# A change to a kernel

A Trainium2 kernel in raw Bass. Each change is traced through the code before it is run; then its result is given, and at the end why.

## The inputs

From the reference program:

~~~python
kernel_name = 'mk_gnn_resnorm_d2_gnn_r8_4d85a6'
~~~

The reference program's inputs, by name, type and shape:

~~~text
x: float32 [6250, 128]
src: int32 [200000]
dst: int32 [200000]
L0_gnn_W: float32 [128, 128]
L0_gnn_att: float32 [1, 4, 64]
L1_gnn_linA_w: float32 [3, 128, 256]
L1_gnn_linA_b: float32 [3, 128]
L1_gnn_linB_w: float32 [3, 1, 128]
L1_gnn_linB_b: float32 [3, 1]
L1_gnn_lin_w: float32 [3, 128, 256]
L1_gnn_lin_b: float32 [3, 128]
L1_gnn_gamma: float32 [2, 128]
L1_gnn_beta: float32 [2, 128]
L1_gnn_final_w: float32 [128, 128]
L1_gnn_final_b: float32 [128]
~~~

## The kernel

This version passes the check below. Parts that the changes do not touch are left out, as marked.

~~~python
from contextlib import ExitStack, contextmanager
import numpy as np
import concourse.bass as bass
from concourse import mybir
F32 = mybir.dt.float32
I32 = mybir.dt.int32
BF16 = mybir.dt.bfloat16
ALU = mybir.AluOpType
ACT = mybir.ActivationFunctionType
P = 128
T = 4
GE = P * T
W = 32
S = 3
H = 4
U = 8
NB = 125
BU = 5
BL = 2 * BU
CH = 250
LOOKAHEAD = 4
SLOPE = 0.2
EPS = 1e-5
BIG = 1e30
C_ID, C_A2, C_A1, C_LH, C_LP, C_B, C_AB = (P * n for n in range(7))
# ... lines 26 to 32 stand in the diff
PREP_WT = PREP_IDX + 4
PREP_WA = PREP_WT + 4
PREP_MORE = PREP_WA + 4
def reached(k0, off, n, done=None):
    if done is not None and not done["ahead"]:
        return False
    return not isinstance(k0, int) or k0 + off >= n
def node_steps(eng, turns, order, per=BU):
    def step(turn, off, new=True):
        for lag, stage in order:
            if reached(turn * per, off, lag) and (new or off < lag):
                stage(turn, off - lag)
    for turn in range(2):
        for off in range(per):
            step(turn, off)
    with eng.Fori(2, turns) as turn:
        for off in range(per):
            step(turn, off)
    for off in range(max(lag for lag, stage in order)):
        step(turns, off, new=False)
# ... lines 53 to 55 left out
def gnn_kernel(nc, x, src, dst, W0, att, linA_w, linA_b, linB_w, linB_b, lin_w, lin_b, gamma, beta, final_w, final_b,
# ... lines 57 to 63 left out
    NG = QP * CQ
# ... lines 65 to 71 left out
    AC = max(NA, N // NB * TW // 2)
# ... lines 73 to 80 left out
    A3 = nc.dram_tensor("mp_dst_rows", (NA, S * D), BF16, kind="Internal").ap()
    REL = nc.dram_tensor("rel_dst", (NG, GE), F32, kind="Internal").ap()
    MORE = nc.dram_tensor("more_windows", (1, NG), I32, kind="Internal").ap()
    BASE = nc.dram_tensor("window_base", (1, NG), I32, kind="Internal").ap()
    with ExitStack() as ctx:
        def sb(name, shape, dt=F32):
            return ctx.enter_context(nc.sbuf_tensor(name, shape, dt))
        def sem(name):
            return ctx.enter_context(nc.semaphore(name))
        PS = [ctx.enter_context(nc.psum_tensor(f"ps{n}", [P, 512], F32)) for n in range(8)]
        xT = sb("xT", [P, N])
        mh = sb("mh", [P, NA])
        acc = sb("acc", [P, 2, AC])
        hT = mh[:, 0:N]
        dstI = acc[0:QP, 0, 0:QW].bitcast(I32)
        srcI = acc[0:QP, 0, QW:2 * QW].bitcast(I32)
        dstF = acc[0:QP, 1, 0:QW]
        srcF = acc[0:QP, 1, QW:2 * QW]
        relF = mh[0:QP, 0:QW]
        idx_all = sb("idx_all", [P, (NG + LOOKAHEAD) * T], I32)
        rel_all = sb("rel_all", [P, NG * T])
# ... lines 102 to 116 left out
        ring = sb("ring", [P, 8, GE])
        relbc = ring[:, 0:4, :]
        selT = ring[:, 4:8, :]
        pen = sb("pen", [P, 2, GE])
        sel = sb("sel", [P, U, T * W])
        selw = sb("selw", [P, 4, T * W])
        selT16 = selT.bitcast(BF16)[:, :, 0:GE]
        awin = sb("awin", [S * W, 4, D], BF16)
        junk = sb("junk", [P, GE])
        weighted = sb("weighted", [P, 4, T * D])
        R = weighted[:, 0:2, :]
        ex = weighted[:, 2:4, :]
        mx = sb("mx", [P, 4, 2])
        sm = sb("sm", [P, 4, S, 2])
        sm16 = sb("sm16", [P, 4, S - 1, 2], BF16)
        rhs16 = sb("rhs16", [P, 2, S, 2 * H], BF16)
        dg = sb("dg", [P, 2, S, W], BF16)
# ... lines 134 to 140 left out
        logit = sb("logit", [P, 4, T])
        gate = sb("gate", [P, 4, T])
        flat = ring[:, :, :].rearrange("p a b -> p (a b)")
# ... lines 144 to 149 left out
        rows_all = acc[:, :, :].rearrange("p s n -> p (s n)")
        a3_all = acc[:, :, :].bitcast(BF16).rearrange("p s n -> p (s n)")
        si_all = weighted[:, :, :].rearrange("p a b -> p (a b)")[:, 0:NT * BU * H]
        yblk = atile[:, :, 0:NB]
        gblk = ring[:, 5:8, :].rearrange("p a b -> p (a b)")[:,
# ... lines 155 to 162 left out
        bmv = sb("bmv", [P, BU, 2])
        bsd = sb("bsd", [P, BU, 1])
        bnm = sb("bnm", [P, BU, 1])
        brs = sb("brs", [P, BU, 1])
        params = sb("params", [P, L, PW])
        cur = sb("cur", [P, PW])
        wraw = G[:, :, :].rearrange("p u c -> p (u c)")[:, 0:L * 4 * D].rearrange("p (l c) -> p l c", l=L)
        fwraw = G[:, :, :].rearrange("p u c -> p (u c)")[:, L * 4 * D:L * 4 * D + D]
        xall = G[:, :, :].rearrange("p u c -> p (u c)")[:, U * T * TW - NT * BU * D:U * T * TW] \
            .rearrange("p (b c) -> p b c", c=D)
        fwT = sb("fwT", [P, D])
        fbcol = sb("fbcol", [P, 1])
        dsel = sb("dsel", [P, H])
        WT = sb("WT", [P, D])
        rhs0 = sb("rhs0", [P, D + 2 * H])
# ... lines 178 to 183 stand in the diff
        pF = sb("pF", [P, 6])
        blkI = junk[:, 2 * P:3 * P].bitcast(I32)
        blkF = junk[:, 3 * P:4 * P]
        headrep = sb("headrep", [P, P], BF16)
        rep4 = sb("rep4", [H, P])
        dh = sb("dh", [P, H])
        dn = sb("dn", [P, W])
        dhc = sb("dhc", [P, H])
        epsc = sb("epsc", [P, 1])
        negbig = sb("negbig", [P, 1])
        bn = sb("bn", [P, 2])
        zeros = sb("zeros", [W, H])
        zeros16 = sb("zeros16", [W, S * D], BF16)
        pads_filled = sem("pads_filled")
        edges_loaded = sem("edges_loaded")
# ... lines 199 to 214 left out
        x_blk = sem("x_blk")
        xT_ps = sem("xT_ps")
        xT_saved = sem("xT_saved")
        xT_blk = sem("xT_blk")
        t0_ps = sem("t0_ps")
        tbl_made = sem("tbl_made")
        tbl_out = [sem(f"tbl_out{n}") for n in range(BU)]
        a_out = [sem(f"a_out{n}") for n in range(2)]
        si_out = sem("si_out")
        idx_ready = sem("idx_ready")
        waited = sem("waited")
        gathered = [sem(f"gathered{n}") for n in range(U)]
        win_in = [sem(f"win_in{n}") for n in range(4)]
        gat_sems = {name: sem(f"gat_{name}") for name in (
                    "selT sel pen sjT mx dg mxs ma hi r1 mid r2 e8s den den4 rhs e8 mnew dd mkept ex "
# ... lines 230 to 240 stand in the diff
        x_idx = sem("x_idx")
        x_rows = sem("x_rows")
        x_win = sem("x_win")
        x_shift = sem("x_shift")
        x_rel = sem("x_rel")
        x_free = sem("x_free")
        def one_by_one(sems, w):
            return dict(ahead=False, rows=lambda k, off: (x_rows, w * 64 + 64),
                                   window=lambda k, off: (x_win, w * 32 + 32), **sems)
        ln_blk = sem("ln_blk")
        ln_numT = sem("ln_numT")
        ln_den = sem("ln_den")
        ln_rden = sem("ln_rden")
        ln_gat = sem("ln_gat")
        ln_y = sem("ln_y")
# ... lines 256 to 292 left out
        def nodes(turn, off, per=BU):
            return bass.ds(turn * (per * NB) + off * NB, NB)
# ... lines 295 to 298 left out
        def row(turn, off, width, lo, n=D):
            return bass.ds(turn * (BL * width) + (off * width + lo), n)
        def chunk(turn, off):
            return bass.ds(turn * (BU * CH) + off * CH, CH)
        block = ctx.enter_context(nc.Block())
        def windows_before(eng, q):
            eng.wait_ge(x_total, L + 1)
            return eng.value_load(windows[0:1, bass.ds(q, 1)], min_val=0, max_val=MAXW)
        @contextmanager
        def extra_windows(eng, q):
            before = windows_before(eng, q)
            total = windows_before(eng, 1)
            with eng.If(total > 0):
                eng.wait_ge(x_counted, 1)
                eng.sem_inc(waited, 1)
                with eng.Fori(0, NG) as g:
                    count = eng.value_load(more[0:1, bass.ds(g, 1)], min_val=0, max_val=N // W)
                    earlier = eng.value_load(first[0:1, bass.ds(g, 1)], min_val=0, max_val=MAXW)
                    base = eng.value_load(base_sb[0:1, bass.ds(g, 1)], min_val=0, max_val=N - 1)
# ... lines 318 to 324 left out
        def _(sp):
# ... lines 326 to 332 left out
            with nc.allow_non_contiguous_dma(reason="columns of small weights"):
# ... lines 334 to 342 left out
                sp.dma_start(params[:, :, C_B:C_B + D],
                             linB_w.rearrange("l o k -> (o l) k").partition_broadcast(P)).then_inc(weights_loaded, 16)
                sp.dma_start(params[:, :, C_AB:C_AB + D], linA_b.partition_broadcast(P)).then_inc(weights_loaded, 16)
                sp.dma_start(params[:, :, C_BB:C_BB + 1], linB_b.partition_broadcast(P)).then_inc(weights_loaded, 16)
# ... lines 347 to 353 left out
            sp.dma_start(REL.rearrange("(q c) e -> q (c e)", c=CQ), relF).then_inc(rel_stored, 16)
# ... lines 355 to 359 left out
            with sp.Fori(0, NT) as it:
                for u in range(BU):
                    sp.wait_ge(tbl_made, it * (3 * BU) + (3 * u + 3))
                    sp.dma_start(T0[bass.ds(it * (NB * BU) + u * NB, NB), :],
                                 tbl[0:NB, u, 0:TW]).then_inc(tbl_out[u], 16)
                sp.dma_start(SI[bass.ds(it * (NB * BU * H), NB * BU * H), :]
                             .rearrange("(b n h) o -> n b (h o)", h=H, n=NB),
                             si_all[0:NB, bass.ds(it * (BU * H), BU * H)]
# ... lines 368 to 376 left out
            def gat_window(k0, off):
                base = sp.value_load(base_sb[0:1, bass.ds(k0 + off, 1)], min_val=0, max_val=N - 1)
                if reached(k0, off, 4):
                    sp.wait_ge(gat["rhs"], k0 + (off - 3))
                sp.dma_start(relbc[:, off % 4, :], REL[bass.ds(k0 + off, 1), :].rearrange("o e -> (o e)")
                             .partition_broadcast(P)).then_inc(win_in[off % 4], 16)
                sp.dma_start(sm[:, off % 4, 0, 0:1], SI[bass.ds(base * H, W * H), :]).then_inc(win_in[off % 4], 16)
# ... lines 384 to 389 left out
            with extra_windows(sp, 0) as at:
                sp.wait_ge(x_free, at.w + (at.q + 1))
                sp.sem_inc(waited, 1)
                sp.dma_start(relbc[:, 0, :], REL[bass.ds(at.g, 1), :].rearrange("o e -> (o e)")
                             .partition_broadcast(P)).then_inc(x_win, 16)
                sp.dma_start(sm[:, 0, 0, 0:1], SI[bass.ds(at.node * H, W * H), :]).then_inc(x_win, 16)
# ... lines 396 to 401 left out
            sp.wait_ge(gat["acc"], NG)
            node_steps(sp, NT // 2, ((0, load_x),), BL)
            with sp.Fori(0, L) as l:
                kl = l * NG
                km = kl + windows_before(sp, l)
                with sp.Fori(0, NT // 2) as it:
                    for half in range(2):
                        sp.wait_ge(l_rows, l * (NT * BU) + it * BL + (half * BU + BU))
                        sp.wait_ge(l_hrows, l * (NT * BU) + it * BL + (half * BU + BU))
                        sp.dma_start(T1[bass.ds(it * (NB * BL) + half * NB * BU, NB * BU), :]
                                     .rearrange("(b n) c -> n b c", n=NB),
                                     rows_all[0:NB, row(it, half * BU, TW, 0, BU * TW)]
                                     .rearrange("n (b c) -> n b c", c=TW)).then_inc(tbl_out[half], 16)
                with sp.Fori(0, NT // 2) as it:
                    for half in range(2):
                        sp.wait_ge(l_alo, l * (NT * BU) + it * BL + (half * BU + BU))
                        sp.dma_start(A3[bass.ds(it * (NB * BL) + half * NB * BU, NB * BU), :]
                                     .rearrange("(b n) c -> n b c", n=NB),
                                     a3_all[0:NB, row(it, half * BU, S * D, 0, BU * S * D)]
                                     .rearrange("n (b c) -> n b c", c=S * D)).then_inc(a_out[half], 16)
                for half in range(2):
                    sp.wait_ge(a_out[half], l * (8 * NT) + 8 * NT)
                sp.sem_inc(waited, 1)
                def window(k0, off):
# ... lines 426 to 433 stand in the diff
                for off in range(U):
                    window(0, off)
                with sp.Fori(1, NG // U) as turn:
                    k0 = turn * U
                    for off in range(U):
                        window(k0, off)
                with extra_windows(sp, l + 1) as at:
                    sp.wait_ge(x_free, at.w + (at.q + 1))
                    sp.sem_inc(waited, 1)
                    sp.dma_start(relbc[0:S * W, 0, :], REL[bass.ds(at.g, 1), :].rearrange("o e -> (o e)")
                                 .partition_broadcast(S * W)).then_inc(x_win, 16)
                    sp.dma_start(awin[:, 0, :],
                                 A3[bass.ds(at.node, W), :].rearrange("n (s d) -> (n s) d", s=S)).then_inc(x_win, 16)
            with sp.Fori(0, NT) as it:
                for u in range(BU):
                    sp.wait_ge(f_out, it * BU + (u + 1))
                    sp.dma_start(out[bass.ds(it * (NB * BU) + u * NB, NB), :],
# ... lines 451 to 454 left out
        def _(pool):
# ... lines 456 to 459 left out
            nc.gpsimd.memset(acc[:, :, :], 0.0).then_inc(acc_cleared, 1)
            nc.gpsimd.memset(mh[:, :], -BIG).then_inc(acc_cleared, 1)
            def gather(table, width, k0, off, before, freed):
# ... lines 463 to 467 left out
                for t in range(T):
                    pool.indirect_dma_start(
                        out=G[:, u, width * t:width * (t + 1)], out_offset=None, in_=table,
                        in_offset=bass.IndirectOffsetOnAxis(ap=idx[:, T * u + t:T * u + t + 1], axis=0),
                    ).then_inc(gathered[u], 16)
            def gather_extra(table, at):
                pool.wait_ge(x_idx, at.w + 1)
                pool.sem_inc(waited, 1)
                for t in range(T):
                    pool.indirect_dma_start(
                        out=G[:, 0, TW * t:TW * (t + 1)], out_offset=None, in_=table,
                        in_offset=bass.IndirectOffsetOnAxis(ap=xidx[:, t:t + 1], axis=0)).then_inc(x_rows, 16)
# ... lines 480 to 496 left out
            with pool.Fori(0, L) as l:
                kl = l * NG
                km = kl + windows_before(pool, l)
                for half in range(2):
                    pool.wait_ge(tbl_out[half], l * (8 * NT) + 24 * NT)
                for off in range(U):
                    gather(T1, TW, 0, off, kl + NG, None)
                with pool.Fori(1, NG // U) as turn:
                    k0 = turn * U
                    for off in range(U):
                        gather(T1, TW, k0, off, kl + k0 + NG, (mp["agg"], km + k0 + (off - U + 1)))
# ... lines 508 to 510 left out
        def _(act):
# ... lines 512 to 514 left out
            for l in range(L):
                act.wait_ge(weightsT_ps, l + 2)
                nc.scalar.copy(params[:, l, C_A2:C_A2 + 4 * D], PS[1 + l][:, :]).then_inc(weightsT_kept, 1)
            def table_xT(turn, off):
# ... lines 519 to 523 left out
                nc.scalar.copy(hblk[:, u, :], PS[u][:, 0:NB]).then_inc(xT_blk, 1)
            def table_save(turn, off):
                act.wait_ge(xT_blk, turn * BU + (off + 1))
                nc.scalar.copy(xT[:, nodes(turn, off)], hblk[:, off % BU, :]).then_inc(xT_saved, 1)
            node_steps(act, NT, ((1, table_xT), (2, table_save)))
            def copy_idx(k0, off):
                nc.scalar.copy(idx[:, T * (off % U):T * (off % U) + T],
                               idx_all[:, bass.ds(k0 * T + off * T, T)]).then_inc(idx_ready, 1)
# ... lines 532 to 534 left out
            def gat_pen(k0, off, done=gat):
                if reached(k0, off, 2, done):
                    act.wait_ge(done["mx"], k0 + (off - 1))
                act.wait_ge(done["selT"], k0 + (off + 1))
                nc.scalar.activation(pen[:, off % 2, :], selT16[:, off % 4, :], ACT.Identity, bias=negbig[:, 0:1],
                                     scale=BIG).then_inc(done["pen"], 1)
            def gat_den4(k0, off, done=gat):
# ... lines 542 to 544 left out
                nc.scalar.copy(den4[:, off % 2, :], PS[6 + off % 2][0:H, 0:W]).then_inc(done["den4"], 1)
            def gat_exp(k0, off, done=gat):
# ... lines 547 to 552 left out
                nc.scalar.activation(ex[:, off % 2, :].rearrange("p (s c) -> p s c", c=C),
                                     al[:, off % 2, 3, :].unsqueeze(2).to_broadcast([P, T * H, C]),
# ... lines 555 to 557 left out
            def gat_step(k0, off, new=True):
                if new:
# ... lines 560 to 563 left out
                if reached(k0, off, 2) and (new or off < 2):
# ... lines 565 to 573 left out
            for off in range(3):
                gat_step(NG, off, new=False)
            def copy_idx_extra(at):
                act.wait_ge(x_free, at.w + (at.q + 1))
                nc.scalar.copy(xidx[:, :], idx_all[:, bass.ds(at.g * T, T)]).then_inc(x_idx, 1)
# ... lines 579 to 582 left out
            def ln_block(turn, off):
# ... lines 584 to 586 left out
                nc.scalar.copy(gblk[:, off % BU, :, :], acc[:, :, nodes(turn, off, BL)]).then_inc(ln_blk, 1)
# ... lines 588 to 594 left out
            def ln_to_x1(turn, off):
                act.wait_ge(ln_x1T, turn * BL + (off + 1))
                nc.scalar.copy(xT[:, nodes(turn, off, BL)], PS[spare(off)][:, 0:NB]).then_inc(ln_x1, 1)
            def ln_to_h(turn, off):
                nc.scalar.copy(hT[:, nodes(turn, off, BL)], PS[spare(off)][:, 0:NB]).then_inc(ln_h, 1)
            act.wait_ge(gat["acc"], NG)
            node_steps(act, NT // 2, ((0, ln_block), (7, ln_sqrt), (10, ln_to_x1), (10, ln_to_h)), BL)
            with act.Fori(0, L) as l:
                kl = l * NG
                km = kl + windows_before(act, l)
# ... lines 605 to 607 left out
                def keep(turn, off):
                    act.wait_ge(l_blk, turn * BL + lb + (off + 1))
                    nc.scalar.copy(hT[:, nodes(turn, off, BL)], hblk[:, off % BU, :]).then_inc(l_kept, 1)
                def h_rows(turn, off):
                    n, u = turn * BL + lb, off % BU
                    act.wait_ge(l_tab_ps, n + (off + 1))
                    nc.scalar.copy(rows_all[0:NB, row(turn, off, TW, 0)], PS[u][0:NB, 0:D]).then_inc(l_hrows, 1)
                node_steps(act, NT // 2, ((3, h_rows), (1, keep)), BL)
                def idx_ahead(k0, off):
                    idx_slot_past(k0, off, 8 * kl + 8 * k0 + 8 * NG)
                    copy_idx(k0, off + LOOKAHEAD)
                for off in range(U - LOOKAHEAD):
                    idx_ahead(0, off)
                def a_high(turn, off):
                    act.wait_ge(l_a_ps, turn * BL + lb + (off + 1))
                    nc.scalar.copy(a3_all[0:NB, row(turn, off, S * D, 0)], PS[off % BU][0:NB, 0:D]).then_inc(l_ahi, 1)
                def a_middle(turn, off):
                    act.wait_ge(l_arem, turn * BL + lb + (off + 1))
                    nc.scalar.copy(a3_all[0:NB, row(turn, off, S * D, D)], atile[0:NB, off % BU, :]).then_inc(l_amid, 1)
                for half in range(2):
# ... lines 628 to 638 stand in the diff
                        gate_of(k0, off - 1)
                for off in range(U):
                    step(0, off)
                with act.Fori(1, NG // U) as turn:
                    k0 = turn * U
                    for off in range(U):
                        step(k0, off)
                step(NG, 0, new=False)
                with extra_windows(act, l + 1) as at:
                    copy_idx_extra(at)
                    gate_of(NG + at.n, 0, one_by_one(mp_sems, at.w))
                def relu(turn, off):
                    act.wait_ge(l_emb_ps, turn * BU + l * (CT * BU) + (off + 1))
                    nc.scalar.activation(hT[:, chunk(turn, off)], PS[off % BU][:, 0:CH], ACT.Relu,
                                         bias=cur[:, C_LB:C_LB + 1]).then_inc(l_emb, 1)
# ... lines 654 to 672 left out
        def _(dve):
            v = nc.vector
            v.memset(dstI, PADDST).then_inc(pads_filled, 1)
            v.memset(srcI, 0).then_inc(pads_filled, 1)
            done = [0]
            def then(ins):
                done[0] += 1
                ins.then_inc(prep, 1)
                dve.wait_ge(prep, done[0])
            dve.wait_ge(iotas_made, 2)
            then(v.tensor_copy(iotaF[:, :], iotaI))
            then(v.tensor_single_scalar(pI[:, 1:2], pI[:, 0:1], 2, ALU.arith_shift_right))
            then(v.tensor_single_scalar(pI[:, 2:3], pI[:, 0:1], H - 1, ALU.bitwise_and))
            then(v.tensor_single_scalar(pI[:, 3:4], pI[:, 0:1], 5, ALU.arith_shift_right))
            then(v.tensor_single_scalar(pI[:, 4:5], pI[:, 0:1], 43, ALU.mult))
            then(v.tensor_single_scalar(pI[:, 5:6], pI[:, 4:5], 7, ALU.arith_shift_right))
            then(v.tensor_copy(pF[:, :], pI[:, :]))
            then(v.tensor_single_scalar(blkI, iotaI[:, 0:P], 5, ALU.arith_shift_right))
# ... lines 691 to 696 stand in the diff
            then(v.tensor_scalar(dn[:, :], iotaF[:, 0:W], pF[:, 1:2], None, ALU.is_equal))
            then(v.tensor_scalar(dhc[:, :], iotaF[:, 0:H], pF[:, 3:4], None, ALU.is_equal))
            then(v.tensor_scalar(dsel[:, :], iotaF[:, 0:H], float(C), pF[:, 0:1], ALU.mult, ALU.is_equal))
            then(v.memset(epsc[:, :], EPS))
            then(v.memset(negbig[:, :], -BIG))
            then(v.memset(zeros[:, :], 0.0))
            then(v.memset(zeros16[:, :], 0.0))
            then(v.memset(bn[:, 0:1], 1.0))
            then(v.memset(bn[:, 1:2], 0.0))
            then(v.memset(params[:, L - 1, C_GA:C_BE + 1], 0.0))
            assert done[0] == PREP_CONST
            dve.wait_ge(edges_loaded, 64)
            then(v.tensor_copy(dstF, dstI))
            dst_g = dstF.rearrange("q (c e) -> q c e", c=CQ)
            then(v.tensor_reduce(moreF[0:QP, :], dst_g, mybir.AxisListType.X, ALU.min))
            then(v.tensor_single_scalar(baseF[0:QP, :], moreF[0:QP, :], float(N - 1), ALU.min))
            then(v.tensor_copy(baseI[0:QP, :], baseF[0:QP, :]))
            then(v.tensor_tensor(relF.rearrange("q (c e) -> q c e", c=CQ), dst_g,
                                 baseF[0:QP, :].unsqueeze(2).to_broadcast([QP, CQ, GE]), ALU.subtract))
# ... lines 716 to 718 left out
            for n, dest in enumerate((rel_all, idx_all)):
# ... lines 720 to 732 left out
            for l in range(L):
                then(v.tensor_copy(params[:, l, C_ID:C_ID + P], ident[:, :]))
# ... lines 735 to 742 left out
            def table_x(turn, off):
# ... lines 744 to 746 left out
                v.tensor_single_scalar(xblk[0:NB, u, :].unsqueeze(1), xall[0:NB, bass.ds(n + off, 1), :], 0.0,
                                       ALU.add).then_inc(x_blk, 1)
            def table_rows(turn, off):
# ... lines 750 to 754 left out
                v.tensor_single_scalar(tbl[0:NB, u, D:2 * D].rearrange("n (w h) -> n w h", h=H),
                                       PS[u][0:NB, P + D:P + D + H].unsqueeze(1).to_broadcast([NB, W, H]), 0.0,
                                       ALU.add).then_inc(tbl_made, 1)
                v.tensor_single_scalar(si_all[0:NB, bass.ds(n * H + off * H, H)], PS[u][0:NB,
# ... lines 759 to 772 left out
            def load_bases(k0, lo, hi):
                regs = base_regs[0:hi - lo]
                dve.load(regs, base_sb[0:1, bass.ds(k0 + lo, hi - lo)])
                for n, reg in enumerate(regs):
                    base[lo + n] = dve.snap(reg, min_val=0, max_val=N - 1)
            iotaW = iotaF[:, 0:W].unsqueeze(1).to_broadcast([P, T, W])
            def make_sel(k0, off, made):
                rel4 = rel_all[:, bass.ds(k0 * T + off * T, T)].unsqueeze(2).to_broadcast([P, T, W])
                v.tensor_tensor(sel[:, off % U, :].rearrange("p (t n) -> p t n", t=T), iotaW, rel4,
                                ALU.is_equal).then_inc(made, 1)
            def make_selT(k0, off, tile, rows, node, made):
                v.tensor_scalar(tile[0:rows, off % 4, :].rearrange("n (t p) -> n p t", t=T),
                                relbc[0:rows, off % 4, :].rearrange("n (p t) -> n p t", t=T),
                                node, None, ALU.is_equal).then_inc(made, 1)
            def gat_selT(k0, off, done=gat):
# ... lines 788 to 790 left out
                dve.wait_ge(*done["window"](k0, off))
                make_selT(k0, off, selT16, P, pF[:, 1:2], done["selT"])
            def gat_sel(k0, off, done=gat):
                if reached(k0, off, U, done):
                    dve.wait_ge(done["nd"], k0 + (off - U + 1))
                make_sel(k0, off, done["sel"])
# ... lines 797 to 830 left out
            def gat_rhs(k0, off, done=gat):
# ... lines 832 to 835 left out
                v.tensor_tensor(rhs16[:, off % 2, :, :].rearrange("p s (a h) -> p s a h", h=H),
                                dh[:, :].unsqueeze(1).unsqueeze(1).to_broadcast([P, S, 2, H]),
                                m.unsqueeze(3).to_broadcast([P, S, 2, H]), ALU.mult).then_inc(done["rhs"], 1)
                v.tensor_tensor(dg[:, off % 2, :, :], dn[:, :].unsqueeze(1).to_broadcast([P, S, W]),
                                m[:, :, 1:2].to_broadcast([P, S, W]), ALU.mult).then_inc(done["dg"], 1)
            def gat_e8s(k0, off, done=gat):
# ... lines 842 to 844 left out
                v.tensor_reduce(e8[:, off % 2, :, :],
                                PS[2 + off % 2][:, 0:T * S * 2 * H].rearrange("p (t s c) -> p t c s", t=T, s=S),
# ... lines 847 to 869 left out
            def gat_mnew(k0, off, done=gat):
                held["mrun"] = mh[:, bass.ds(base[off], W)]
# ... lines 872 to 893 left out
            def gat_tt(k0, off, done=gat):
                held["run"] = acc[:, :, bass.ds(base[off], W)]
# ... lines 896 to 900 left out
                if reached(k0, off, 1, done):
                    dve.wait_ge(done["acc"], k0 + off)
                v.tensor_tensor(t2[:, 1, :, :], nd, e[:, 1:2, :].to_broadcast([P, 2, W]),
                    ALU.mult).then_inc(done["tt"], 1)
                v.tensor_tensor(t2[:, 0, :, :], held["run"], e[:, 0:1, :].to_broadcast([P, 2, W]),
                                ALU.mult).then_inc(done["tt"], 1)
            def gat_acc(k0, off, done=gat):
                t2 = tt[:, off % 2, :, :].rearrange("p a (s n) -> p a s n", s=2)
                dve.wait_ge(done["tt"], 2 * k0 + (2 * off + 2))
                v.tensor_tensor(held["run"], t2[:, 0, :, :], t2[:, 1, :, :], ALU.add).then_inc(done["acc"], 1)
# ... lines 911 to 914 left out
            def gat_step(k0, off, new=True):
                for lag, stage in gat_order:
                    if reached(k0, off, lag) and (new or off < lag):
# ... lines 918 to 930 left out
            for off in range(5):
                gat_step(NG, off, new=False)
            def make_extra_sel(at, tile, rows, node, selT_done, sel_done, window):
                v.tensor_single_scalar(shift[:, :], iotaF[:, bass.ds(at.k + 1, 1)], float(W),
                    ALU.mult).then_inc(x_shift, 1)
                dve.wait_ge(x_shift, at.w + 1)
                v.tensor_scalar(xrel[:, :], rel_all[:, bass.ds(at.g * T, T)], shift[:, 0:1], None,
                                ALU.subtract).then_inc(x_rel, 1)
                dve.wait_ge(*window)
                v.tensor_scalar(tile[0:rows, 0, :].rearrange("n (t p) -> n p t", t=T),
                                relbc[0:rows, 0, :].rearrange("n (p t) -> n p t", t=T),
                                shift[0:rows, 0:1], node, ALU.subtract, ALU.is_equal).then_inc(selT_done, 1)
                dve.wait_ge(x_rel, at.w + 1)
                v.tensor_tensor(sel[:, 0, :].rearrange("p (t n) -> p t n", t=T), iotaW,
                                xrel[:, :].unsqueeze(2).to_broadcast([P, T, W]), ALU.is_equal).then_inc(sel_done, 1)
            dve.wait_ge(gat["acc"], NG)
# ... lines 947 to 952 left out
            with dve.If(total > 0):
                one, sums = R[32:33, 0, 0:NG], (junk[32:33, 0:NG], pen[32:33, 0, 0:NG])
                added(v.tensor_copy(one, more))
# ... lines 956 to 961 left out
                added(v.tensor_tensor(sums[1 - n], sums[n], one, ALU.subtract))
# ... lines 963 to 965 left out
            with extra_windows(dve, 0) as at:
# ... lines 967 to 969 left out
                make_extra_sel(at, selT16, P, pF[:, 1:2], now["selT"], now["sel"], now["window"](0, 0))
# ... lines 971 to 974 left out
                dve.wait_ge(now["acc"], k0 + 1)
# ... lines 976 to 989 left out
            def ln_divide(turn, off):
# ... lines 991 to 994 left out
                v.tensor_tensor(grows[0:NB, u, :].rearrange("n (h c) -> n h c", h=H),
                                PS[u][0:NB, 0:D].rearrange("n (h c) -> n h c", h=H),
                                dens[0:NB, u, 1, :].unsqueeze(2).to_broadcast([NB, H, C]), ALU.mult).then_inc(ln_gat, 1)
# ... lines 998 to 1028 left out
            with dve.Fori(0, L) as l:
                kl = l * NG
                km = kl + windows_before(dve, l)
                dve.wait_ge(l_bn, l * 4 + 1)
                v.tensor_copy(cur[:, :], params[:, bass.ds(l, 1), :].rearrange("p o c -> p (o c)")).then_inc(l_cur, 1)
# ... lines 1034 to 1055 left out
                def a_rest(turn, off):
                    n, u = turn * BL + lb, off % BU
                    if reached(turn * BL, off, BU):
                        dve.wait_ge(l_alo, n + (off - BU + 1))
                    dve.wait_ge(l_ahi, n + (off + 1))
                    v.tensor_tensor(atile[0:NB, u, :], PS[u][0:NB, 0:D], a3_all[0:NB, row(turn, off, S * D, 0)],
                                    ALU.subtract).then_inc(l_arem, 1)
                def a_low(turn, off):
                    dve.wait_ge(l_amid, turn * BL + lb + (off + 1))
                    v.tensor_tensor(a3_all[0:NB, row(turn, off, S * D, 2 * D)], atile[0:NB, off % BU, :],
                                    a3_all[0:NB, row(turn, off, S * D, D)], ALU.subtract).then_inc(l_alo, 1)
                dve.wait_ge(l_tab_ps, lb + NT * BU)
                dve.wait_ge(l_kept, lb + NT * BU)
                dve.sem_inc(waited, 1)
                node_steps(dve, NT // 2, ((5, a_low), (0, again), (3, a_rest)), BL)
                for half in range(2):
# ... lines 1072 to 1083 stand in the diff
                    if reached(k0, off, 2, done):
                        dve.wait_ge(done["logit"], km + k0 + (off - 1))
                    dve.wait_ge(done["hk"], km + k0 + (off + 1))
                    v.tensor_tensor(pen[:, off % 2, :].rearrange("p (t c) -> p t c", t=T),
                                    PS[off % 2][:, :].rearrange("p (t c) -> p t c", t=T),
                                    Grows[:, off % U, :, D:2 * D], ALU.add).then_inc(done["hidden"], 1)
                def mp_logit(k0, off, done=mp):
                    if reached(k0, off, 1, done):
                        dve.wait_ge(done["logit"], km + k0 + off)
                    if reached(k0, off, 4, done):
                        dve.wait_ge(done["gate"], km + k0 + (off - 3))
                    dve.wait_ge(done["hidden"], km + k0 + (off + 1))
                    for t in range(T):
                        v.scalar_tensor_tensor(junk[:, P * t:P * t + P], pen[:, off % 2, P * t:P * t + P], 0.0,
                                               cur[:, C_B:C_B + D], ALU.max, ALU.mult,
                                               accum_out=logit[:, off % 4, t:t + 1]).then_inc(
                                                   done["logit"] if t == T - 1 else done["part"], 1)
                def mp_C(k0, off, done=mp):
                    dve.wait_ge(done["gate"], km + k0 + (off + 1))
                    v.tensor_tensor(selw[:, off % 4, :].rearrange("p (t n) -> p t n", t=T),
                                    sel[:, off % U, :].rearrange("p (t n) -> p t n", t=T),
                                    gate[:, off % 4, :].unsqueeze(2).to_broadcast([P, T, W]),
                                    ALU.mult).then_inc(done["selw"], 1)
                def mp_E(k0, off, done=mp):
                    run = acc[:, 0, bass.ds(base[off], W)]
                    dve.wait_ge(done["agg"], km + k0 + (off + 1))
# ... lines 1110 to 1116 stand in the diff
                            stage(k0, off - lag)
                load_bases(0, 0, U)
                dve.wait_ge(l_clear, l + 1)
                for off in range(U):
                    step(0, off)
                with dve.Fori(1, NG // U) as turn:
                    k0 = turn * U
                    load_bases(k0, -U, U)
                    for off in range(U):
                        step(k0, off)
                load_bases(NG, -U, 0)
                for off in range(4):
                    step(NG, off, new=False)
                dve.wait_ge(mp["acc"], km + NG)
                dve.sem_inc(x_free, 1)
                with extra_windows(dve, l + 1) as at:
                    now, k0 = one_by_one(mp_sems, at.w), NG + at.n
                    dve.wait_ge(x_free, at.w + (at.q + 1))
                    base[0] = at.node
                    make_extra_sel(at, selT16, S * W, pF[0:S * W, 5:6], now["selT"], now["sel"], now["window"](0, 0))
                    for stage in (mp_hidden, mp_logit, mp_C, mp_E):
                        stage(k0, 0, now)
                    dve.wait_ge(now["acc"], km + k0 + 1)
                    dve.sem_inc(x_free, 1)
                def emb_stats(turn, off):
                    dve.wait_ge(l_emb, turn * BU + l * (CT * BU) + (off + 1))
                    v.bn_stats(stats[:, bass.ds(turn * BU + off, 1), :].rearrange("p o s -> p (o s)"),
# ... lines 1144 to 1187 left out
        def _(pe):
            mm, tr = nc.tensor.matmul, nc.tensor.transpose
            pe.wait_ge(prep, PREP_IDENT)
            pe.wait_ge(weights_loaded, 16 * NW)
            tr(PS[0][:, 0:D], rhs0[:, 0:D], ident[:, :])
            tr(PS[0][:, D:2 * D], fwraw, ident[:, :]).then_inc(weightsT_ps, 1)
            for l in range(L):
                for n, c in enumerate((D, 0, 2 * D, 3 * D)):
                    i = tr(PS[1 + l][:, n * D:n * D + D], wraw[:, l, c:c + D], ident[:, :])
                i.then_inc(weightsT_ps, 1)
            for n, lst in enumerate((relF, srcF)):
                pe.wait_ge(prep, (PREP_REL, PREP_SRC)[n])
                for t in range(T):
                    if n:
                        pe.wait_ge(prep, PREP_SRC + t + 1)
                    for c in range(CQ):
                        i = tr(PS[4 + t][:, P * c:P * c + QP],
                               lst[:, GE * c:GE * c + GE].rearrange("q (p t) -> q p t", t=T)[:, :, t],
                               ident[0:QP, 0:QP])
                    i.then_inc(edgesT_ps, 1)
            pe.wait_ge(prep, PREP_WT)
            mm(PS[0][:, 2 * D:2 * D + 2 * H], WT[:, :], ablk[:, :], start=True, stop=True).then_inc(wa_ps, 1)
            pe.wait_ge(prep, PREP_WA)
            pe.wait_ge(weightsT_kept, L)
            def table_turn(turn, off):
# ... lines 1213 to 1216 left out
                tr(PS[u][:, 0:NB], xblk[0:NB, u, :], ident[0:NB, 0:NB]).then_inc(xT_ps, 1)
            def table_gat(turn, off):
                n, u = turn * BU, off % BU
                pe.wait_ge(xT_blk, n + (off + 1))
                mm(PS[u][0:NB, P:P + D + 2 * H], hblk[:, u, :], rhs0[:, :], start=True, stop=True).then_inc(t0_ps, 1)
            node_steps(pe, NT, ((1, table_turn), (2, table_gat)))
            def gat_sjT(k0, off, done=gat):
# ... lines 1224 to 1226 left out
                for t in range(T):
                    i = tr(PS[off % 2][:, P * t:P * t + P], Grows[:, off % U, t, D:2 * D], ident[:, :])
                i.then_inc(done["sjT"], 1)
            def gat_e8(k0, off, done=gat):
# ... lines 1231 to 1234 left out
                pe.wait_ge(done["selT"], k0 + (off + 1))
                pe.wait_ge(done["rhs"], k0 + (off + 1))
                for t in range(T):
                    mm(PS[2 + b][:, S * 2 * H * t:S * 2 * H * t + S * 2 * H], selT16[:, off % 4, P * t:P * t + P],
                       rhs16[:, b, :, :].rearrange("p s c -> p (s c)"), start=True, stop=True)
                pe.wait_ge(done["dg"], k0 + (off + 1))
                for s in range(S):
                    i = mm(PS[2 + b][:, P:P + W], headrep[:, :], dg[:, b, s, :], start=(s == 0), stop=(s == S - 1))
                i.then_inc(done["e8"], 1)
            def gat_den(k0, off, done=gat):
# ... lines 1245 to 1247 left out
                pe.wait_ge(done["sel"], k0 + (off + 1))
                pe.wait_ge(done["ex"], k0 + (off + 1))
                for t in range(T):
                    i = mm(PS[6 + b][0:H, 0:W], ex[:, b, D * t:D * t + D:C], sel[:, off % U, W * t:W * t + W],
                           start=(t == 0), stop=(t == T - 1))
                i.then_inc(done["den"], 1)
            def gat_nd(k0, off, done=gat):
# ... lines 1255 to 1258 left out
                mm(PS[4 + b][:, W:2 * W], rep4[:, :], den4[:, b, :], start=True, stop=True)
                pe.wait_ge(done["R"], k0 + (off + 1))
                for t in range(T):
                    i = mm(PS[4 + b][:, 0:W], R[:, b, D * t:D * t + D], sel[:, off % U, W * t:W * t + W],
                           start=(t == 0), stop=(t == T - 1))
                i.then_inc(done["nd"], 1)
            def gat_step(k0, off, new=True):
                if new:
                    gat_sjT(k0, off)
                for lag, stage in ((3, gat_den), (4, gat_nd), (1, gat_e8)):
                    if reached(k0, off, lag) and (new or off < lag):
# ... lines 1270 to 1276 left out
            for off in range(4):
                gat_step(NG, off, new=False)
# ... lines 1279 to 1281 left out
            def ln_turn(turn, off):
# ... lines 1283 to 1286 left out
                tr(PS[u][0:NB, 0:D], gblk[:, u, 0, :], ident[:, :])
                mm(PS[u][0:NB, P:P + H], gblk[:, u, 1, :], dsel[:, :], start=True, stop=True).then_inc(ln_numT, 1)
            def ln_back(turn, off):
# ... lines 1290 to 1295 left out
                tr(PS[spare(off)][:, 0:NB], x1rows[0:NB, u, :], ident[0:NB, 0:NB]).then_inc(ln_x1T, 1)
            node_steps(pe, NT // 2, ((9, ln_back), (1, ln_turn)), BL)
            with pe.Fori(0, L) as l:
                kl = l * NG
                km = kl + windows_before(pe, l)
# ... lines 1301 to 1303 left out
                def table(turn, off):
                    n, u = turn * BL + lb, off % BU
                    if reached(turn * BL, off, BU):
                        pe.wait_ge(l_hrows, n + (off - BU + 1))
                    since = spare_since(off)
                    if reached(turn * BL, off, since):
                        pe.wait_ge(l_rows, n + (off - since + 1))
                    pe.wait_ge(l_blk, n + (off + 1))
                    mm(PS[spare(off)][0:NB, 0:D], hblk[:, u, :], cur[:, C_A2:C_A2 + D], start=True, stop=True)
                    tr(PS[u][0:NB, 0:D], hblk[:, u, :], ident[:, :]).then_inc(l_tab_ps, 1)
                node_steps(pe, NT // 2, ((1, table),), BL)
                def table_a(turn, off):
                    n, u = turn * BL + lb, off % BU
                    if reached(turn * BL, off, BU):
                        pe.wait_ge(l_arem, n + (off - BU + 1))
                    pe.wait_ge(l_ablk, n + (off + 1))
                    mm(PS[u][0:NB, 0:D], hblk[:, u, :], cur[:, C_A1:C_A1 + D], start=True,
                        stop=True).then_inc(l_a_ps, 1)
# ... lines 1322 to 1327 stand in the diff
                    pe.wait_ge(*done["window"](kl + k0, off))
                    pe.wait_ge(done["selT"], km + k0 + (off + 1))
                    for t in range(T):
                        i = mm(PS[off % 2][:, D * t:D * t + D], selT16[0:S * W, off % 4, P * t:P * t + P],
                               awin[:, off % 4, :], start=True, stop=True)
                    i.then_inc(done["hk"], 1)
                def mp_agg(k0, off, done=mp):
                    if reached(k0, off, 2, done):
                        pe.wait_ge(done["acc"], km + k0 + (off - 1))
                    pe.wait_ge(done["selw"], km + k0 + (off + 1))
                    for t in range(T):
                        i = mm(PS[2 + off % 2][:, 0:W], Grows[:, off % U, t, 0:D], selw[:, off % 4, W * t:W * t + W],
                               start=(t == 0), stop=(t == T - 1))
                    i.then_inc(done["agg"], 1)
                def step(k0, off, new=True):
# ... lines 1343 to 1348 stand in the diff
                with pe.Fori(1, NG // U) as turn:
                    k0 = turn * U
                    for off in range(U):
                        step(k0, off)
                for off in range(3):
                    step(NG, off, new=False)
                with extra_windows(pe, l + 1) as at:
                    for stage in (mp_hk, mp_agg):
                        stage(NG + at.n, 0, one_by_one(mp_sems, at.w))
                pe.wait_ge(mp["acc"], km + NG)
                pe.sem_inc(waited, 1)
                def emb(turn, off):
                    n, c = turn * BU + l * (CT * BU), chunk(turn, off)
                    if reached(turn * BU, off, BU):
                        pe.wait_ge(l_emb, n + (off - BU + 1))
                    mm(PS[off % BU][:, 0:CH], cur[:, C_LH:C_LH + D], hT[:, c], start=True, stop=False)
                    mm(PS[off % BU][:, 0:CH], cur[:, C_LP:C_LP + D], acc[:, 0, c], start=False,
                       stop=True).then_inc(l_emb_ps, 1)
                node_steps(pe, CT, ((0, emb),))
            def f_linear(turn, off):
# ... lines 1369 to 1371 left out
                mm(PS[spare(off)][:, 0:NB], fwT[:, :], hT[:, nodes(turn, off, BL)], start=True,
                    stop=True).then_inc(f_lin, 1)
            def f_turn(turn, off):
# ... lines 1375 to 1378 left out
                tr(PS[u][0:NB, 0:D], yblk[:, u, :], ident[:, :]).then_inc(f_yT, 1)
# ... lines 1380 to 1398 left out
~~~

## The check

Each version is built for the chip and then run in the instruction-level simulator with its race detector on. The run must end, and the outputs must be finite and agree with the reference within bounds. A version can fail by a data race, a semaphore race, a deadlock, NaN or inf, wrong values, a read of memory that it has not written, or a refusal by the build. The simulator fills memory that was never written with NaN and refuses most reads of bytes that still belong to an earlier tile.

## Change 1, to the kernel above

~~~diff
--- before.py
+++ after.py
@@ -26,7 +26,7 @@
 C_BB, C_LB, C_GA, C_BE = (P * 7 + n for n in range(4))
 PW = P * 7 + 4
 PREP_IDENT = 10
-PREP_CONST = PREP_IDENT + 13
+PREP_CONST = PREP_IDENT + 14
 PREP_REL = PREP_CONST + 5
 PREP_SRC = PREP_REL + 1
 PREP_IDX = PREP_SRC + 2 * T + 1
@@ -178,6 +178,7 @@
         acol = sb("acol", [P, 2])
         ablk = sb("ablk", [P, 2 * H])
         ident = sb("ident", [P, P])
+        ident16 = sb("ident16", [P, P], BF16)
         iotaI = junk[:, 0:IW].bitcast(I32)
         iotaF = sb("iotaF", [P, IW])
         pI = sb("pI", [P, 6], I32)
@@ -230,11 +231,11 @@
                     "ee R nd tt acc").split()}
         gat_sems["al"] = [sem(f"gat_al{n}") for n in range(4)]
         mp_sems = {name: sem(f"mp_{name}") for name in (
-                    "selT sel hk hidden part logit gate selw agg acc").split()}
+                    "selT sel rep hk hidden part logit gate selw agg acc").split()}
         gat = dict(ahead=True, rows=lambda k, off: (gathered[off % U], 8 * k + 64 * (off // U + 1)),
                               window=lambda k, off: (win_in[off % 4], 8 * k + 32 * (off // 4 + 1)), **gat_sems)
         mp = dict(ahead=True, rows=lambda k, off: (gathered[off % U], 8 * k + (8 * NG + 64 * (off // U + 1))),
-                             window=lambda k, off: (win_in[off % 4], 8 * k + (8 * NG + 32 * (off // 4 + 1))), **mp_sems)
+                             window=lambda k, off: (win_in[off % 4], 4 * k + (8 * NG + 16 * (off // 4 + 1))), **mp_sems)
         x_total = sem("x_total")
         x_counted = sem("x_counted")
         x_scan = sem("x_scan")
@@ -426,8 +427,6 @@
                     base = sp.value_load(base_sb[0:1, bass.ds(k0 + off, 1)], min_val=0, max_val=N - 1)
                     if reached(k0, off, 4):
                         sp.wait_ge(mp["hk"], km + k0 + (off - 3))
-                    sp.dma_start(relbc[0:S * W, off % 4, :], REL[bass.ds(k0 + off, 1), :].rearrange("o e -> (o e)")
-                                 .partition_broadcast(S * W)).then_inc(win_in[off % 4], 16)
                     sp.dma_start(awin[:, off % 4, :],
                                  A3[bass.ds(base, W), :].rearrange("n (s d) -> (n s) d",
                                      s=S)).then_inc(win_in[off % 4], 16)
@@ -628,11 +627,18 @@
                     act.wait_ge(tbl_out[half], l * (8 * NT) + 24 * NT)
                 act.sem_inc(waited, 1)
                 node_steps(act, NT // 2, ((2, a_high), (4, a_middle)), BL)
+                def mp_selT(k0, off, done=mp):
+                    if reached(k0, off, 4, done):
+                        act.wait_ge(done["hk"], km + k0 + (off - 3))
+                    act.wait_ge(done["rep"], km + k0 + (off + 1))
+                    nc.scalar.copy(selT16[0:S * W, off % 4, :], PS[4 + off % 2][0:S * W, :]).then_inc(done["selT"], 1)
                 def gate_of(k0, off, done=mp):
                     act.wait_ge(done["logit"], km + k0 + (off + 1))
                     nc.scalar.activation(gate[:, off % 4, :], logit[:, off % 4, :], ACT.Sigmoid,
                                          bias=cur[:, C_BB:C_BB + 1]).then_inc(done["gate"], 1)
                 def step(k0, off, new=True):
+                    if new:
+                        mp_selT(k0, off)
                     if reached(k0, off, U - LOOKAHEAD) and new:
                         idx_ahead(k0, off)
                     if reached(k0, off, 1):
@@ -691,6 +697,7 @@
             then(v.tensor_copy(blkF, blkI))
             then(v.tensor_scalar(ident[:, :], iotaF[:, 0:P], pF[:, 0:1], None, ALU.is_equal))
             assert done[0] == PREP_IDENT
+            then(v.tensor_copy(ident16[:, :], ident[:, :]))
             then(v.tensor_scalar(headrep[:, :], blkF, pF[:, 2:3], None, ALU.is_equal))
             then(v.tensor_scalar(rep4[:, :], blkF[0:H, :], pF[0:H, 0:1], None, ALU.is_equal))
             then(v.tensor_scalar(dh[:, :], iotaF[:, 0:H], pF[:, 2:3], None, ALU.is_equal))
@@ -1072,12 +1079,9 @@
                     dve.wait_ge(a_out[half], l * (8 * NT) + 8 * NT)
                 dve.sem_inc(waited, 1)
                 v.memset(acc[:, 0, 0:NA], 0.0).then_inc(l_clear, 1)
-                def mp_selT(k0, off, done=mp):
-                    if reached(k0, off, 4, done):
-                        dve.wait_ge(done["hk"], km + k0 + (off - 3))
-                    dve.wait_ge(*done["window"](kl + k0, off))
-                    make_selT(k0, off, selT16, S * W, pF[0:S * W, 5:6], done["selT"])
                 def mp_sel(k0, off, done=mp):
+                    if reached(k0, off, U, done):
+                        dve.wait_ge(done["rep"], km + k0 + (off - U + 1))
                     make_sel(k0, off, done["sel"])
                 def mp_hidden(k0, off, done=mp):
                     dve.wait_ge(*done["rows"](kl + k0, off))
@@ -1110,7 +1114,7 @@
                     if reached(k0, off, 1, done):
                         dve.wait_ge(done["acc"], km + k0 + off)
                     v.tensor_tensor(run, run, PS[2 + off % 2][:, 0:W], ALU.add).then_inc(done["acc"], 1)
-                mp_order = ((1, mp_hidden), (4, mp_E), (0, mp_selT), (1, mp_logit), (2, mp_C), (0, mp_sel))
+                mp_order = ((0, mp_sel), (1, mp_hidden), (4, mp_E), (1, mp_logit), (2, mp_C))
                 def step(k0, off, new=True):
                     for lag, stage in mp_order:
                         if reached(k0, off, lag) and (new or off < lag):
@@ -1322,6 +1326,15 @@
                 pe.wait_ge(l_hrows, lb + NT * BU)
                 pe.sem_inc(waited, 1)
                 node_steps(pe, NT // 2, ((1, table_a),), BL)
+                def mp_rep(k0, off, done=mp):
+                    if reached(k0, off, 2, done):
+                        pe.wait_ge(done["selT"], km + k0 + (off - 1))
+                    pe.wait_ge(done["sel"], km + k0 + (off + 1))
+                    for t in range(T):
+                        one = sel[:, off % U, W * t:W * t + W].bitcast(BF16).rearrange("e (n b) -> e n b", b=2)
+                        i = mm(PS[4 + off % 2][0:S * W, P * t:P * t + P],
+                               one[:, :, 1:2].to_broadcast([P, W, S]), ident16[:, :], start=True, stop=True)
+                    i.then_inc(done["rep"], 1)
                 def mp_hk(k0, off, done=mp):
                     if reached(k0, off, 2, done):
                         pe.wait_ge(done["hidden"], km + k0 + (off - 1))
@@ -1343,6 +1356,7 @@
                     if reached(k0, off, 3) and (new or off < 3):
                         mp_agg(k0, off - 3)
                     if new:
+                        mp_rep(k0, off)
                         mp_hk(k0, off)
                 for off in range(U):
                     step(0, off)
~~~

### Trace

1. The diff, hunk by hunk.
 - `PREP_CONST` goes from +13 to +14.
 - `ident16` is added, [P, 128] BF16.
 - Semaphore `mp_rep` is added, and the mp `window` count changes to `4 * k + (8 * NG + 16 * (off // 4 + 1))`.
 - SP stops loading `relbc` in `window`.
 - ACT gains `mp_selT`, PS[4 + off % 2] to `selT16`, first in its step.
 - DVE fills `ident16`.
 - DVE loses `mp_selT`, `mp_sel` waits on `rep`, and `mp_order` puts `mp_sel` first.
 - PE gains `mp_rep`, from `sel` and `ident16` into PS[4] and PS[5].
 - PE calls `mp_rep` before `mp_hk`.

2. Prep counts. After the IDENT assert come ident16, headrep, rep4, dh, dn, dhc, dsel, epsc, negbig, zeros, zeros16, two bn memsets and params: 14. `assert done[0] == PREP_CONST` holds with 24, and the later constants derive from it. `ident16` is copied from `ident` after `then` waited for it. PE later waits on `PREP_WA`, which is above 11, so `ident16` is written before `mp_rep`.

3. Window counts. In GAT each slot gets two DMAs per window, NG/4 windows: 32 * NG/4 = 8 NG. In mp one DMA remains: 16 * NG/4 = 4 NG per layer. The argument is `kl + k0`. For l=0, k0=0, off=0 the wait is 8NG+16; off=4 gives 8NG+32; k0=8, off=0 gives 8NG+48, the third use of slot 0. For l=1 the start is 12NG+16. All match. The DMA of window k+4 is issued after `hk` of window k, which had waited for window k, so two mp DMAs never share a slot's count. Extra windows use `x_win`, still two DMAs and 32 each.

4. Does the matmul compute the same selection? fp32 1.0 is 0x3F800000. Its upper 16 bits, element b=1, are bf16 1.0; 0.0 gives 0.0. The stationary operand is [128, 32, 3], M = 96, with column m = 3n + s. The output is out[m, p] = sel[p, n]. Old rows compared with `pF[:, 5]`, built as 43p >> 7: p=3 gives 1, p=95 gives 4085 >> 7 = 31. That is p // 3 over 0 to 95, and `awin` is "(n s) d". Columns are P*t + p; the old code had "(t p)" from REL "(p t)", and `rel_all` is transposed with the same "(p t)" split. Values agree.

5. Legality. Both operands are bf16 in SBUF and start on 2-byte multiples. The output is fp32, 96 partitions from 0, 4 * 128 = 512 columns, exactly one bank. Each `start=True` clears the bank's bits, but no column group accumulates over several matmuls, so earlier data stays. ACT reads fp32 PSUM and writes bf16 SBUF, [96, 512] on both sides. The zero step in the stationary pattern is a later dimension, not dimension 0; the Trainium skill's SBUF page describes later dimensions as element steps along the partition, so the encoding holds it. The growth is 256 bytes.

6. Who used PS[4] and PS[5] before window 0 of a layer? `table_a` writes PS[off % BU], read by ACT `a_high` and DVE `a_rest`. `mp_rep` waits `sel`; DVE issues that only after `a_out` of both halves. `a_out` follows `l_alo`, which follows `l_amid`, then `l_arem`, then `l_ahi`. Both readers are finished. For PS[5], if `spare` selects it, the DVE reader is counted by `l_rows`, which SP waited on before A3 went out. Closed through the same chain.

7. PS reuse inside the loop. `mp_rep` at k0=0, off=2 waits `selT` >= km+1, the copy of window 0. At k0=8, off=0 it waits km+7, the copy of window 6, also bank 4. Correct. hk has banks 0 and 1, agg banks 2 and 3. After the last window, `emb` writes PS[4] behind `acc` >= km+NG, and acc follows hk, which waited `selT`. Closed.

8. `selT16` slots. ACT writing window 4 waits `hk` >= km+1. The first four windows of a layer have no hk wait. They wait `rep`, behind earlier `hk` on PE, and the previous layer's `hk` also passed through hidden and acc. Ring areas used in the table phase (aliases partly left out) end with DVE, ACT and PE stages behind `a_out` and `l_a_ps`, before `sel`. Extra windows let DVE write slot 0 only after acc >= km+NG, which includes all ACT copies.

9. `sel` slots. PE is a new reader. Window 8 waits `rep` >= km+1, the read of window 0; window 15 waits km+8. `mp_C` reads on DVE after a wait on gate, which now depends on rep and hence on sel's completion. Taking `mp_selT` out of DVE also removes its waits on hk and window. `hidden` waits hk, and hk waits the window, so these stay covered. `selw` slot (s-2)%4 was last read by agg(s-6), and `mp_E` waited agg(s-4) earlier in the same step.

10. Does the pipeline cycle? DVE step s needs hk(s-1), agg(s-4), gate(s-2). PE step s-1 runs agg(s-4), which needs selw(s-4) from DVE step s-2; then rep(s-1), which needs sel(s-1) from DVE step s-1 and selT(s-3); then hk(s-1), which needs selT(s-1) and hidden(s-3) from DVE step s-2. ACT step s-1 runs selT(s-1) from rep(s-1), then gate(s-2) from logit(s-2), DVE step s-1. Every edge points back. `idx_ahead` needs only an older gather by its placement, though `idx_slot_past` is left out. The tail needs no more rep or selT.

11. Counts with extra windows. `km = kl + windows_before(...)`, and all mp semaphores that are waited on, except `rep`, also count in the extra windows. Extra windows increment selT and sel on DVE, hk and agg on PE, but the PE tuple is `(mp_hk, mp_agg)`: nothing increments `rep`. If total is X > 0 and a second layer exists, rep ends layer 0 at NG while layer 1 waits up to NG + X + NG; it reaches only 2NG. ACT's last copy would hang. With X = 0, km = kl and rep matches exactly.

12. Is X positive for these inputs? The block is guarded by `eng.If(total > 0)`, and X counts groups of 512 edges whose destinations span more than 32 nodes. The input generator is left out. The main path handles one window per group, and the rest is written as a fallback, which suggests X = 0 for the checked graph but does not prove it.

13. Weighing. The only fault found is conditional: a hang in the second layer if any group needs an extra window. On the main path, counts, banks and slots close. The riskiest new access is `mp_rep` writing PS[4] and PS[5] right after the A-table phase, closed by `dve.wait_ge(a_out[half], ...)` before `make_sel` and by PE's wait on `sel`. The forecast is a pass, with the uncounted `rep` as the main risk.

Verdict before the run: it passes the check (chance of passing: 79 in 100).

### Result

The version was refused by the build.

~~~text
AssertionError: matmul: the stationary operand (lhsT) lowers to [[2048, 128], [2, 32], [0, 3]], which must be a [K, M] pattern with exactly one free dimension (got 3 dims including the partition dim); slice or rearrange lhsT so its free dims merge (the compiler back end: "RHS AP can only have one free dimension")
  line 1191, in gnn_kernel: @block.tensor
  line 1362, in _: step(0, off)
  line 1359, in step: mp_rep(k0, off)
  line 1335, in mp_rep: i = mm(PS[4 + off % 2][0:S * W, P * t:P * t + P],
~~~

## Trying a fix

The message belongs to `mp_rep` in `@block.tensor`. Its stationary operand lowers to `[2048, 128], [2, 32], [0, 3]`: 128 partitions, the 32 upper bf16 halves of fp32 `sel` two elements apart, and each of them three times for `S`. A step of 2 and a step of 0 cannot merge, so two free dimensions remain where one is allowed. The change's `bitcast` with `to_broadcast([P, W, S])` set it off. Step 5 looked only at the encoding. This repair stores the 96 columns side by side, in the order 3n + s that `awin` has. DVE can write them from `sel`; the unused upper bf16 halves of `selT` hold `T * W * S` = 384 elements per slot, so no space is added. Beside it, step 11's uncounted `rep` needs `kl` instead of `km`.

~~~diff
--- before.py
+++ after.py
@@ -122,4 +122,5 @@
         selw = sb("selw", [P, 4, T * W])
         selT16 = selT.bitcast(BF16)[:, :, 0:GE]
+        sel3 = selT.bitcast(BF16)[:, :, GE:GE + T * W * S]
         awin = sb("awin", [S * W, 4, D], BF16)
         junk = sb("junk", [P, GE])
@@ -232,5 +233,5 @@
         gat_sems["al"] = [sem(f"gat_al{n}") for n in range(4)]
         mp_sems = {name: sem(f"mp_{name}") for name in (
-                    "selT sel rep hk hidden part logit gate selw agg acc").split()}
+                    "selT sel wide rep hk hidden part logit gate selw agg acc").split()}
         gat = dict(ahead=True, rows=lambda k, off: (gathered[off % U], 8 * k + 64 * (off // U + 1)),
                               window=lambda k, off: (win_in[off % 4], 8 * k + 32 * (off // 4 + 1)), **gat_sems)
@@ -631,5 +632,5 @@
                     if reached(k0, off, 4, done):
                         act.wait_ge(done["hk"], km + k0 + (off - 3))
-                    act.wait_ge(done["rep"], km + k0 + (off + 1))
+                    act.wait_ge(done["rep"], kl + k0 + (off + 1))
                     nc.scalar.copy(selT16[0:S * W, off % 4, :], PS[4 + off % 2][0:S * W, :]).then_inc(done["selT"], 1)
                 def gate_of(k0, off, done=mp):
@@ -1081,7 +1082,11 @@
                 v.memset(acc[:, 0, 0:NA], 0.0).then_inc(l_clear, 1)
                 def mp_sel(k0, off, done=mp):
-                    if reached(k0, off, U, done):
-                        dve.wait_ge(done["rep"], km + k0 + (off - U + 1))
                     make_sel(k0, off, done["sel"])
+                    if reached(k0, off, 4, done):
+                        dve.wait_ge(done["rep"], kl + k0 + (off - 3))
+                    dve.wait_ge(done["sel"], km + k0 + (off + 1))
+                    v.tensor_single_scalar(sel3[:, off % 4, :].rearrange("p (x s) -> p x s", s=S),
+                                           sel[:, off % U, :].unsqueeze(2).to_broadcast([P, T * W, S]), 0.0,
+                                           ALU.add).then_inc(done["wide"], 1)
                 def mp_hidden(k0, off, done=mp):
                     dve.wait_ge(*done["rows"](kl + k0, off))
@@ -1330,9 +1335,8 @@
                     if reached(k0, off, 2, done):
                         pe.wait_ge(done["selT"], km + k0 + (off - 1))
-                    pe.wait_ge(done["sel"], km + k0 + (off + 1))
+                    pe.wait_ge(done["wide"], kl + k0 + (off + 1))
                     for t in range(T):
-                        one = sel[:, off % U, W * t:W * t + W].bitcast(BF16).rearrange("e (n b) -> e n b", b=2)
                         i = mm(PS[4 + off % 2][0:S * W, P * t:P * t + P],
-                               one[:, :, 1:2].to_broadcast([P, W, S]), ident16[:, :], start=True, stop=True)
+                               sel3[:, off % 4, S * W * t:S * W * t + S * W], ident16[:, :], start=True, stop=True)
                     i.then_inc(done["rep"], 1)
                 def mp_hk(k0, off, done=mp):
~~~

Each stationary slice is now 96 adjacent bf16 elements, one free dimension. DVE waits for its own `sel` before it reads it, and for `rep` of four windows back before it overwrites a slot, a count that `hidden` already implies. `rep` and the new semaphore count no extra windows, so both use `kl`. The main risks are a left-out alias of the upper halves of `selT` in the table phase, and an ordering fault that the refusal hid. Chance of passing: 77 in 100.

The patched version passed the check.

The run confirms that the 96 stored columns are accepted and give right values; the patched version was not run on a chip. It cures the fault for the check, at the price of one more DVE instruction per window and a wait on `sel`. No run tested `kl` alone. "Step 5 looked only at the encoding" is false: it checked dtypes, starts and banks. "unused" is too wide: `flat` and `gblk` also cover parts of these halves. That the halves are free in the window loop, and that earlier uses have ended by then, rests partly on left-out lines.

## Why change 1 failed

The deciding rule comes from the message: a matmul's stationary operand is [K, M] with exactly one free dimension. Two free dimensions of more than one element each merge only if the outer step equals the inner step times the inner count; here that would need 2 = 0 * 3. Before the change DVE built `selT16` from the broadcast `relbc`, and the printed stationary operands were plain or evenly stepped slices.

On a chip. The build refuses this version, so no program exists and nothing reaches a chip.

The trace in hindsight. Step 5 went wrong. It judged the zero step by the SBUF page's general account of later dimensions and concluded "the encoding holds it". That account says how steps are addressed, not how many free dimensions a stationary operand may have. Step 4 had already written the shape as [128, 32, 3] without lowering it to steps and counts. The printed stationary operands that pass, such as `selT16[0:S * W, off % 4, P * t:P * t + P]` and the strided `ex[:, b, D * t:D * t + D:C]`, each have one free dimension.

Step 11 found a real second fault, conditional on X > 0, which no run showed. It placed the hang too late. In the second layer PE issues `mp_rep` of window 0 and then `mp_hk`, which waits for `selT`. So `rep` stops at NG + 1, while ACT's first copy waits for NG + X + 1. The patched version counts the waits on `rep` from `kl`, in ACT and in DVE, and so removes this hang.

Step 12 also misread X. It counts extra windows, not groups: `more` holds a count for each group, up to `N // W`, and `make_extra_sel` shifts by `at.k + 1` windows, so one group can add several.

To carry over. When a change gives matmul a broadcast or bitcast stationary operand, write its lowered [step, count] pairs and check that the free dimensions merge into one; a repeat with step 0 inside a stepped dimension does not merge.
